# A change to a kernel

A Trainium2 kernel in raw Bass. Each change is traced through the code before it is run; then its result is given, and at the end why.

## The inputs

From the reference program:

~~~python
kernel_name = 'mk_adaln_d1_jaxref_r8_1d2f2d'
~~~

The reference program's inputs, by name, type and shape:

~~~text
L0_attn_tokens: float32 [32, 256, 128]
L0_attn_norm_w: float32 [128]
L0_attn_Wq: float32 [128, 1024]
L0_attn_Wkv: float32 [128, 2048]
L0_attn_Wout: float32 [1024, 128]
L0_attn_Wg: float32 [128, 16]
L0_ffn_Wg: float32 [128, 512]
L0_ffn_bg: float32 [512]
L0_ffn_Wu: float32 [128, 512]
L0_ffn_bu: float32 [512]
L0_ffn_Wd: float32 [512, 128]
L0_ffn_bd: float32 [128]
L0_ffn_Wq: float32 [128, 512]
L0_ffn_keys: float32 [4, 64, 2, 64]
L0_ffn_down_embed: float32 [512, 128]
L0_ffn_up_embed: float32 [512, 128]
L0_c: float32 [32, 128]
L0_wmod: float32 [128, 768]
~~~

## The kernel

This version passes the check below. Parts that the changes do not touch are left out, as marked.

~~~python
import concourse.bass as bass
from concourse import mybir
from contextlib import ExitStack
F32 = mybir.dt.float32
F32R = mybir.dt.float32r
ALU = mybir.AluOpType
ACT = mybir.ActivationFunctionType
AX_X = mybir.AxisListType.X
B, N, D = 32, 256, 128
P = 128
TB = N // P
H, DH = 16, 64
NP = H // 2
DI = H * DH
BLOCKS = TB * (TB + 1) // 2
SW = BLOCKS * P
F = 512
FC = F // P
NE = 512
EC = NE // P
RH, NK, KD, TK = 4, 64, 64, 8
NX = NE // NK
NCAND = 20
SCALE = float(DH) ** -0.5
GV = 2 * DI
VCUT = (0, 4, 10, H)
NV = len(VCUT) - 1
LN_EPS = 1e-5
RMS_EPS = 2.0 ** -23
MASKED = -1e30
LARGEST = 3e38
NW = 4
BANK = 512
NMOD = 7
SHARED = (1, 3, 5, 7)
SA, CA, GA, GD, GB, COL = range(NMOD - 1)
def program(nc, x, norm_w, Wq, Wkv, Wout, Wgate, fWg, fbg, fWu, fbu, fWd, fbd, fWq, keys,
            down, up, cond, wmod, out):
    ctx = ExitStack()
    with ctx:
        def sb(name, shape, dt=F32):
            return ctx.enter_context(nc.sbuf_tensor(name, shape, dt))
        def sem(name):
            return ctx.enter_context(nc.semaphore(name))
        ident = sb("ident", [P, P])
# ... lines 46 to 54 left out
        w_d = sb("w_d", [P, FC, D])
        w_up = sb("w_up", [P, EC, D])
        def parts(name, shape):
            return sb(name + "_high", shape, F32R), sb(name + "_low", shape, F32R)
# ... lines 59 to 77 left out
        mods_dram = nc.dram_tensor("mods_dram", [B, NMOD * D], F32, kind="Internal").ap()
# ... lines 79 to 95 left out
        qk = sb("qk", [P, 4, 2 * N])
# ... lines 97 to 110 left out
        h2T = parts("h2T", [P, N])
        sh = sb("sh", [P, TB, 2 * RH, NK])
        ex = sb("ex", [P, TB, 2 * RH, NK])
# ... lines 114 to 117 left out
        top8 = sb("top8", [P, TB, RH, TK])
        zz = sb("zz", [P, TB, RH])
        rz = sb("rz", [P, TB, RH])
        fsum = sb("fsum", [P, TB, RH, NX, NK])
        fexp = sb("fexp", [P, TB, RH, NE])
        junk = sb("junk", [P, NE])
        wsum = sb("wsum", [P, TB, NE])
        tot = sb("tot", [P, TB])
        u_sb = sb("u_sb", [P, FC, N])
        g_t = sb("g_t", [P, FC, N])
        d_t = sb("d_t", [P, TB, NE])
        eT = sb("eT", [P, TB, EC, P])
        yo = sb("yo", [P, TB, D])
        spare1 = fsum[:, :, :, :, :].rearrange("p k h i j -> p (k h i j)")
        w_qkv = spare1[:, 0:3 * DI + H]
        spare2 = fexp[:, :, :, :].rearrange("p k h e -> p (k h e)")
        w_g, w_u, w_down, w_sim = (spare2[:, n * F:(n + 1) * F] for n in range(4))
        pS = ctx.enter_context(nc.psum_tensor("pS", [P, 2, 2, BANK], F32))
        pW = [ctx.enter_context(nc.psum_tensor(f"pW{n}", [P, BANK], F32)) for n in range(NW)]
        load_c, load_wmod, load_bd, load_nw = sem("load_c"), sem("load_wmod"), sem("load_bd"), sem("load_nw")
        load_q, load_k, load_gv, load_keys = sem("load_q"), sem("load_k"), sem("load_gv"), sem("load_keys")
        load_down, load_w = sem("load_down"), sem("load_w")
        nwq_ready, qkv_high, qkv_low = sem("nwq_ready"), sem("qkv_high"), sem("qkv_low")
        const_pool, const_dve = sem("const_pool"), sem("const_dve")
        su_pe, su_act, su_dve = sem("su_pe"), sem("su_act"), sem("su_dve")
        mods_stored = sem("mods_stored")
        per = {}
        def ev(name, n):
            s = sem(name)
            per[name] = (s, n)
            return name
        def at(name, batch, k):
            return batch * per[name][1] + k
        def S(name):
            return per[name][0]
        x_loaded, res_loaded = ev("x_loaded", 16), ev("res_loaded", 16)
        col_loaded = ev("col_loaded", 16)
        modA_loaded, modB_loaded, modC_loaded = ev("modA_loaded", 16), ev("modB_loaded", 16), ev("modC_loaded", 16)
        out_stored = ev("out_stored", 16)
# ... lines 157 to 163 left out
        t_full, pT_ready = ev("t_full", NP), ev("pT_ready", NP)
        coef_ready = ev("coef_ready", NP)
        xT_high, h2T_high, h2T_mod = ev("xT_high", 1), ev("h2T_high", 1), ev("h2T_mod", 1)
# ... lines 167 to 169 left out
        top_d_ready, tops_ready = ev("top_d_ready", 1), ev("tops_ready", 1)
        cand_ready, rz_ready = ev("cand_ready", 1), ev("rz_ready", 1)
        f_ready = [ev(f"f{k}_ready", 1) for k in range(TB)]
# ... lines 173 to 178 left out
        eo_ready = [ev(f"eo{k}_ready", 1) for k in range(TB)]
        y_gated = ev("y_gated", 1)
        order = [("V", 0, 0), ("QK", 2, 0), ("QK", 3, 0), ("V", 3, 0), ("PV", 6, -1), ("GU", 1, -2),
                 ("PV", 7, -1), ("D", 0, -2), ("V", 1, 0), ("D", 1, -2), ("GU", 2, -2), ("op", 0, -1),
                 ("PV", 0, 0), ("PV", 1, 0), ("QK", 4, 0), ("GU", 3, -2), ("QK", 5, 0), ("V", 4, 0),
                 ("hT", 0, -1), ("PV", 2, 0), ("QK", 6, 0), ("V", 2, 0), ("sim", 0, -1), ("V", 5, 0),
                 ("QK", 7, 0), ("PV", 3, 0), ("sim", 1, -1), ("ET", 0, -2), ("PV", 4, 0), ("PV", 5, 0),
                 ("xT", 0, 1), ("ET", 1, -2), ("y", 0, -2), ("GU", 0, -1), ("QK", 0, 1), ("QK", 1, 1)]
        assert len(order) % NW == 0, len(order)
        bank_of, off_of, place, count = {}, {}, {}, {}
        for n, (name, k, off) in enumerate(order):
            key = (n % NW, off)
            bank_of[name, k], off_of[name, k] = n % NW, off
            place[name, k] = count.get(key, 0)
            count[key] = place[name, k] + 1
        work_full = {key: ev(f"work_full{key[0]}_{key[1] + 2}", n) for key, n in count.items()}
        work_free = {key: ev(f"work_free{key[0]}_{key[1] + 2}", n) for key, n in count.items()}
        class Work:
            def __init__(self, eng, i):
                self.eng, self.i = eng, i
            def live(self, off):
                return not isinstance(self.i, int) or 0 <= self.i + off < B
            def has(self, name, k=0):
                return self.live(off_of[name, k])
            def key(self, name, k):
                return bank_of[name, k], off_of[name, k]
            def batch(self, name, k=0):
                return self.i + off_of[name, k]
            def bank(self, name, k=0):
                return pW[bank_of[name, k]]
            def before(self, name, k):
                mine = [j for j in order if bank_of[j[0], j[1]] == bank_of[name, k]]
                n = [j[:2] for j in mine].index((name, k))
                for back in range(1, 4 * len(mine)):
                    turns, m = divmod(n - back, len(mine))
                    pn, pk, off = mine[m]
                    if self.live(turns + off):
                        return pn, pk, turns + off
                return None
            def wait_free(self, name, k=0, after=(), off=None):
                need = {}
                prev = self.before(name, k)
                for pn, pk, turn in [(*j, off) for j in after] + ([prev] if prev else []):
                    key = self.key(pn, pk)
                    need[key] = max(need.get(key, (turn, 0)), (turn, place[pn, pk] + 1))
                for key, (turn, n) in need.items():
                    e = work_free[key]
                    self.eng.wait_ge(S(e), at(e, self.i + turn, n))
            def filled(self, ins, name, k=0):
                ins.then_inc(S(work_full[self.key(name, k)]), 1)
            def wait_full(self, name, k=0, b=None):
                e = work_full[self.key(name, k)]
                self.eng.wait_ge(S(e), at(e, self.batch(name, k) if b is None else b, place[name, k] + 1))
            def release(self, ins, name, k=0):
                ins.then_inc(S(work_free[self.key(name, k)]), 1)
            def wait_released(self, name, k=0, b=None):
                e = work_free[self.key(name, k)]
                self.eng.wait_ge(S(e), at(e, self.batch(name, k) if b is None else b, place[name, k] + 1))
        def cols_of(k):
            return slice(k * P, (2 * k + 1) * P)
        def den(p):
            return pS[:, p % 2, :, SW:SW + TB]
        def run(eng, body, first=3, tail=1):
            for i in range(-1, first):
                body(i)
            with eng.Fori(first, B - tail) as i:
                body(i)
            for i in range(B - tail, B + 2):
                body(i)
        block = ctx.enter_context(nc.Block())
        @block.sync
        def _(sp):
            sp.dma_start(x_in[:, :, :], x[0:1].rearrange("o (k p) d -> p (o k) d", p=P)).then_inc(S(x_loaded), 16)
            sp.dma_start(nw[:, :], norm_w.rearrange("(d o) -> d o", o=1), allow_slow_non_contiguous=True).then_inc(load_nw, 16)
            for a in range(2):
                sp.dma_start(fwq_sb[:, :, a, :], fWq[:, a * RH * KD:(a + 1) * RH * KD].rearrange("d (h n) -> d h n", h=RH)).then_inc(load_keys, 16)
# ... lines 255 to 262 left out
            sp.dma_start(w_u[:, :], fWu).then_inc(load_w, 16)
            sp.dma_start(b_g[:, :], fbg.rearrange("(c p) -> p c", p=P), allow_slow_non_contiguous=True).then_inc(load_w, 16)
            sp.dma_start(b_u[:, :], fbu.rearrange("(c p) -> p c", p=P), allow_slow_non_contiguous=True).then_inc(load_w, 16)
            sp.dma_start(w_d[:, :, :], fWd.rearrange("(c p) n -> p c n", p=P)).then_inc(load_w, 16)
            sp.dma_start(w_up[:, :, :], up.rearrange("(c p) n -> p c n", p=P)).then_inc(load_w, 16)
            def load_modA(b):
                sp.dma_start(modA[:, :, :].rearrange("p m d -> p (m d)"),
                             mods_dram[bass.ds(b, 1), SA * D:(CA + 1) * D].broadcast_to([P, 2 * D])).then_inc(S(modA_loaded), 16)
            def body(i):
                w = Work(sp, i)
# ... lines 273 to 280 left out
                if w.live(0):
# ... lines 282 to 284 left out
                    if w.live(-1):
                        sp.wait_ge(S(h2T_high), at(h2T_high, i - 1, 1))
                    sp.dma_start(col[:, :], mods_dram[bass.ds(i, 1), COL * D:(COL + 2) * D].rearrange("o (d m) -> d (o m)", m=2)).then_inc(S(col_loaded), 16)
                if w.live(-2):
# ... lines 289 to 301 left out
        def _(pool):
# ... lines 303 to 323 left out
            def body(i):
                w = Work(pool, i)
                f, g = i - 1, i - 2
                def candidates():
                    if w.live(-2):
                        pool.wait_ge(S(tops_ready), at(tops_ready, g, 1))
                        kh = TB * RH
                        tx, ty = tops[:, 0], tops[:, 1]
                        c = cand[:, :, :, :].rearrange("p k h n -> p (k h) n")
                        nc.gpsimd.tensor_tensor(c[:, :, 0:8], ty, tx[:, :, 0:1].broadcast_to([P, kh, 8]), ALU.mult)
                        nc.gpsimd.tensor_tensor(c[:, :, 8:12], ty[:, :, 0:4], tx[:, :, 1:2].broadcast_to([P, kh, 4]), ALU.mult)
                        nc.gpsimd.tensor_tensor(c[:, :, 12:16].rearrange("p n (a b) -> p n a b", a=2),
                                                tx[:, :, 2:4].unsqueeze(3).broadcast_to([P, kh, 2, 2]),
                                                ty[:, :, 0:2].unsqueeze(2).broadcast_to([P, kh, 2, 2]), ALU.mult)
                        nc.gpsimd.tensor_tensor(c[:, :, 16:20], tx[:, :, 4:8], ty[:, :, 0:1].broadcast_to([P, kh, 4]),
                                                ALU.mult).then_inc(S(cand_ready), 1)
                def products(k):
                    if w.live(-2):
                        for h in range(RH):
                            ins = nc.gpsimd.tensor_tensor(
                                fsum[:, k, h], ex[:, k, h, 0:NX].unsqueeze(2).broadcast_to([P, NX, NK]),
                                ex[:, k, RH + h, :].unsqueeze(1).broadcast_to([P, NX, NK]), ALU.mult)
                        ins.then_inc(S(f_ready[k]), 1)
# ... lines 347 to 352 left out
                def add_heads(k):
                    if w.live(-2):
                        pool.wait_ge(S(pool_sum[k]), at(pool_sum[k], g, 1))
                        for h in range(0, RH, 2):
                            ins = nc.gpsimd.tensor_tensor(fexp[:, k, h, :], fexp[:, k, h, :], fexp[:, k, h + 1, :], ALU.add)
                        ins.then_inc(S(pool_sum[k]), 1)
                        pool.wait_ge(S(pool_sum[k]), at(pool_sum[k], g, 2))
                        nc.gpsimd.tensor_tensor(wsum[:, k, :], fexp[:, k, 0, :], fexp[:, k, 2, :], ALU.add).then_inc(S(wsum_ready[k]), 1)
                def fold(k):
                    if w.live(-2):
                        pool.wait_ge(S(tot_ready[k]), at(tot_ready[k], g, 1))
                        apart()
                        nc.gpsimd.tensor_scalar(wsum[:, k, NE - 1:NE], wsum[:, k, NE - 1:NE], tot[:, k:k + 1], float(RH),
                                                ALU.subtract, ALU.add).then_inc(S(pool_sum[k]), 1)
                        pool.wait_ge(S(pool_sum[k]), at(pool_sum[k], g, 3))
                        w.wait_released("D", k, g)
                        nc.gpsimd.tensor_tensor(d_t[:, k, :], d_t[:, k, :], wsum[:, k, :], ALU.mult).then_inc(S(eo_ready[k]), 1)
                def rstd1():
                    if w.live(1):
                        pool.wait_ge(S(rstd1_in), at(rstd1_in, i + 1, 1))
                        apart()
                        nc.gpsimd.tensor_scalar(ve1[:, :], mv1[:, :, 1], LN_EPS, None, ALU.add).then_inc(S(pool_chain1), 1)
                        pool.wait_ge(S(pool_chain1), at(pool_chain1, i + 1, 1))
                        nc.gpsimd.tensor_tensor(rs1[:, :], ve1[:, :], expo[:, :], ALU.pow).then_inc(S(rstd1_out), 1)
                def rms1():
                    if w.live(1):
                        pool.wait_ge(S(rstd1_in), at(rstd1_in, i + 1, 2))
                        apart()
                        nc.gpsimd.tensor_scalar(me1[:, :], ms1[:, :], 1.0 / D, RMS_EPS, ALU.mult, ALU.add).then_inc(S(pool_chain1), 1)
                        pool.wait_ge(S(pool_chain1), at(pool_chain1, i + 1, 2))
                        nc.gpsimd.tensor_tensor(rr1[:, :], me1[:, :], expo[:, :], ALU.pow).then_inc(S(rstd1_out), 1)
                def rstd2():
                    if w.live(-1):
                        pool.wait_ge(S(rstd2_in), at(rstd2_in, f, 1))
                        apart()
                        nc.gpsimd.tensor_scalar(ve2[:, :], mv2[:, :, 1], LN_EPS, None, ALU.add).then_inc(S(pool_chain2), 1)
                        pool.wait_ge(S(pool_chain2), at(pool_chain2, f, 1))
                        nc.gpsimd.tensor_tensor(rs2[:, :], ve2[:, :], expo[:, :], ALU.pow).then_inc(S(rstd2_out), 1)
                def add_bias():
                    if w.live(-2):
                        w.wait_released("op", 0, g)
                        pool.wait_ge(S(modB_loaded), at(modB_loaded, g, 16))
                        if w.live(-3):
                            w.wait_released("y", 0, g - 1)
                        nc.gpsimd.tensor_tensor(x2g[:, :, :], x2[:, :, :], modB[:, 1:2, :].broadcast_to([P, TB, D]),
                                                ALU.add).then_inc(S(x2g_ready), 1)
                candidates()
                products(0)
                products(1)
                weigh(0)
                add_bias()
                add_heads(0)
                fold(0)
                rstd2()
                weigh(1)
                rstd1()
                add_heads(1)
                rms1()
                fold(1)
# ... lines 412 to 415 left out
        def _(act):
            act.dma_start(c_sb[:, :], cond).then_inc(load_c, 16)
            act.dma_start(wmod_sb[:, :], wmod).then_inc(load_wmod, 16)
            act.dma_start(bd_sb[:, :], fbd.rearrange("(o d) -> o d", o=1).broadcast_to([B, D])).then_inc(load_bd, 16)
            act.wait_ge(load_c, 16)
            nc.scalar.activation(c_th[:, :], c_sb[:, :], ACT.Tanh, scale=0.5).then_inc(su_act, 1)
            def prepare():
                act.wait_ge(su_pe, 6)
                nc.scalar.copy(w_sim[:, 0:RH * NK], pS[:, 0, 0, 0:RH * NK])
                nc.scalar.copy(w_sim[:, RH * NK:2 * RH * NK], pS[:, 0, 1, 0:RH * NK]).then_inc(su_act, 1)
                act.wait_ge(load_gv, 32)
                nc.scalar.activation(s_qkv[0][:, GV:], w_qkv[:, GV:], ACT.Copy, scale=nw[:, 0:1]).then_inc(qkv_high, 1)
                act.wait_ge(su_pe, 7)
                nc.scalar.copy(w_down[:, :], pS[:, 1, 0, :]).then_inc(su_act, 1)
            def body(i):
                w = Work(act, i)
                f, g = i - 1, i - 2
                def evacuate(dst, src, name, k=0):
                    w.wait_full(name, k)
                    w.release(nc.scalar.copy(dst, src), name, k)
                def weighted(p):
                    if w.has("PV", p):
                        evacuate(aoT[:, p, :], w.bank("PV", p)[:, 0:N], "PV", p)
                def copy_transposes(p, off):
                    if w.live(off):
                        b = i + off
                        act.wait_ge(S(t_full), at(t_full, b, p + 1))
                        nc.scalar.copy(pT[:, p % 2], pS[:, p % 2, :, 0:SW]).then_inc(S(pT_ready), 1)
                def exp_scores(p):
                    if w.live(0):
                        act.wait_ge(S(max_ready), at(max_ready, i, p + 1))
                        for h in range(2):
                            for k in range(TB):
# ... lines 449 to 451 left out
                def scale_head(p):
                    if w.live(0):
                        act.wait_ge(S(coef_ready), at(coef_ready, i, p + 1))
                        for k in range(TB):
                            ins = nc.scalar.activation(p_sb[:, p % 2, 1, cols_of(k)], pS[:, p % 2, 1, cols_of(k)], ACT.Copy, scale=coef[:, p % 2, 1, k:k + 1])
                        ins.then_inc(S(p1_ready), 1)
                def queries(p):
                    if w.has("QK", p):
                        evacuate(qk[:, p % 4, :], w.bank("QK", p)[:, :], "QK", p)
                def values(n):
                    if w.has("V", n):
                        k, c = divmod(n, NV)
                        heads = slice(VCUT[c] * DH, VCUT[c + 1] * DH)
                        w.wait_full("V", n)
                        bank = w.bank("V", n)
                        first = 0
                        if c == 0:
                            first = H
                            if k == 0 and w.live(-1):
                                act.wait_ge(S(coef_ready), at(coef_ready, i - 1, NP))
                            nc.scalar.activation(g_th[:, k, :], bank[:, 0:H], ACT.Tanh, scale=0.5)
                        w.release(nc.scalar.copy(v[:, k, heads], bank[:, first:first + heads.stop - heads.start]), "V", n)
                def down_tanh(k):
                    if w.has("D", k):
                        w.wait_full("D", k)
                        nc.scalar.activation(d_t[:, k, :], w.bank("D", k)[:, :], ACT.Tanh, scale=0.5).then_inc(S(d_act), 1)
                def gate_up(c):
                    if w.has("GU", c):
                        w.wait_full("GU", c)
                        bank = w.bank("GU", c)
                        nc.scalar.activation(g_t[:, c, :], bank[:, 0:N], ACT.Tanh, bias=b_gh[:, c:c + 1], scale=0.5)
                        nc.scalar.activation(u_sb[:, c, :], bank[:, N:2 * N], ACT.Identity,
                                             bias=b_u[:, c:c + 1]).then_inc(S(gu_act), 1)
                def expert_exp(k):
                    if w.live(-1):
                        w.wait_released("sim", k)
                        nc.scalar.activation(ex[:, k].rearrange("p h n -> p (h n)"), sh[:, k].rearrange("p h n -> p (h n)"),
                                             ACT.Exp)
                        if k == TB - 1:
                            act.wait_ge(S(top_d_ready), at(top_d_ready, f, 1))
                            if w.live(-2):
                                act.wait_ge(S(cand_ready), at(cand_ready, g, 1))
                            nc.scalar.activation(tops[:, :, :, :].rearrange("p a h n -> p (a h n)"), top_d[:, :, :, :].rearrange("p a h n -> p (a h n)"),
                                                 ACT.Exp).then_inc(S(tops_ready), 1)
                def total(k):
                    if w.live(-2):
                        act.wait_ge(S(wsum_ready[k]), at(wsum_ready[k], g, 1))
                        nc.scalar.activation(junk[:, :], wsum[:, k, :], ACT.Copy, accum_out=tot[:, k:k + 1]).then_inc(S(tot_ready[k]), 1)
                def rms_scale():
                    if w.live(1):
                        act.wait_ge(S(rstd1_out), at(rstd1_out, i + 1, 2))
                        for k in range(TB):
                            ins = nc.scalar.activation(xr[:, k, :], h1[:, k, :], ACT.Copy, scale=rr1[:, k:k + 1])
                        ins.then_inc(S(xr_ready), 1)
                def experts(k):
                    if w.has("ET", k):
                        evacuate(eT[:, k].rearrange("p c t -> p (c t)"), w.bank("ET", k)[:, :], "ET", k)
                def modulate_h():
                    if w.has("hT"):
                        w.wait_full("hT")
                        act.wait_ge(S(col_loaded), at(col_loaded, f, 16))
                        o = w.bank("hT")[:, 0:N]
                        nc.scalar.activation(o, o, ACT.Identity, bias=col[:, 0:1], scale=col[:, 1:2]).then_inc(S(h2T_mod), 1)
                def high_part(high, parts, name):
                    if w.has(name):
                        if name == "hT":
                            act.wait_ge(S(h2T_mod), at(h2T_mod, f, 1))
                        else:
                            w.wait_full(name)
                        nc.scalar.copy(parts[0][:, :], w.bank(name)[:, 0:N]).then_inc(S(high), 1)
                copy_transposes(7, -1)
                queries(2)
                values(0)
                queries(3)
                exp_scores(0)
                weighted(6)
                values(3)
                gate_up(1)
                exp_scores(1)
                weighted(7)
                down_tanh(0)
                scale_head(1)
                copy_transposes(0, 0)
# ... lines 535 to 592 left out
        def _(dve):
# ... lines 594 to 681 left out
            def body(i):
# ... lines 683 to 716 left out
                def gated_down(k):
                    if w.has("D", k):
                        dve.wait_ge(S(d_act), at(d_act, w.batch("D", k), k + 1))
                        ins = nc.vector.scalar_tensor_tensor(out=d_t[:, k, :], in0=d_t[:, k, :], scalar=1.0, in1=w.bank("D", k)[:, :],
                                                             op0=ALU.add, op1=ALU.mult)
                        w.release(ins, "D", k)
                def bias_product(c):
                    if w.has("GU", c):
                        dve.wait_ge(S(gu_act), at(gu_act, w.batch("GU", c), c + 1))
                        nc.vector.scalar_tensor_tensor(out=w.bank("GU", c)[:, 0:N], in0=w.bank("GU", c)[:, 0:N], scalar=b_g[:, c:c + 1],
                                                       in1=u_sb[:, c, :], op0=ALU.add, op1=ALU.mult).then_inc(S(gu_prod), 1)
                def gate_product(c):
                    if w.has("GU", c):
                        dve.wait_ge(S(gu_prod), at(gu_prod, w.batch("GU", c), c + 1))
                        w.release(nc.vector.scalar_tensor_tensor(out=g_t[:, c, :], in0=g_t[:, c, :], scalar=1.0, in1=w.bank("GU", c)[:, 0:N],
                                                                 op0=ALU.add, op1=ALU.mult), "GU", c)
                def low_part(high, parts, name):
                    if w.has(name):
                        dve.wait_ge(S(high), at(high, w.batch(name), 1))
                        w.release(nc.vector.tensor_tensor(parts[1][:, :], w.bank(name)[:, 0:N], parts[0][:, :], ALU.subtract), name)
# ... lines 737 to 761 left out
                def ln2_modulate():
                    if w.live(-1):
                        dve.wait_ge(S(rstd2_out), at(rstd2_out, f, 1))
                        for k in range(TB):
                            ins = nc.vector.tensor_scalar(h2[:, k, :], x2[:, k, :], mv2[:, k, 0:1], rs2[:, k:k + 1], ALU.subtract, ALU.mult)
                        ins.then_inc(S(h2_ready), 1)
                def shift(k):
                    if w.has("sim", k):
                        w.wait_full("sim", k)
                        sim = w.bank("sim", k)[:, :].rearrange("p (a h n) -> p a h n", a=2, n=NK)
                        heads = slice(k * RH, (k + 1) * RH)
                        apart()
                        for a in range(2):
                            for h in range(RH):
                                ins = nc.vector.max(top_s[:, a, k * RH + h, :], sim[:, a, h, :])
                        link(ins, head_chain, f)
                        w.release(nc.vector.tensor_tensor(sh[:, k].rearrange("p (a h) n -> p a h n", a=2), sim,
                                                          top_s[:, :, heads, 0:1].broadcast_to([P, 2, RH, NK]), ALU.subtract), "sim", k)
                        if k == TB - 1:
                            nc.vector.tensor_tensor(top_d[:, :, :, :], top_s[:, :, :, :], top_s[:, :, :, 0:1].broadcast_to([P, 2, TB * RH, TK]),
                                                    ALU.subtract).then_inc(S(top_d_ready), 1)
                            done(head_chain)
                def thresholds():
                    if w.live(-2):
                        dve.wait_ge(S(cand_ready), at(cand_ready, g, 1))
                        apart()
                        for kk in range(TB):
                            for h in range(RH):
                                ins = nc.vector.max(top8[:, kk, h, :], cand[:, kk, h, :])
                        link(ins, tail_chain, g)
                        link(nc.vector.reduce_sum(zz[:, :, :], top8[:, :, :, :], AX_X), tail_chain, g)
                        nc.vector.reciprocal(rz[:, :, :], zz[:, :, :]).then_inc(S(rz_ready), 1)
                        done(tail_chain)
                def choose(k, half):
                    if w.live(-2):
                        if k == 0 and half == 0:
                            dve.wait_ge(S(rz_ready), at(rz_ready, g, 1))
                        dve.wait_ge(S(f_ready[k]), at(f_ready[k], g, 1))
                        for h in range(half * RH // 2, (half + 1) * RH // 2):
                            ins = nc.vector.tensor_scalar(fexp[:, k, h, :], fsum[:, k, h].rearrange("p i j -> p (i j)"),
                                                          top8[:, k, h, TK - 1:TK], rz[:, k, h:h + 1], ALU.is_ge, ALU.mult)
                        if half == 1:
                            ins.then_inc(S(masks_ready), 1)
                def finish():
                    if w.has("y"):
                        w.wait_full("y")
                        dve.wait_ge(S(modC_loaded), at(modC_loaded, g, 16))
                        o = w.bank("y")[:, 0:N].rearrange("p (k d) -> p k d", k=TB)
                        nc.vector.tensor_tensor(o, o, modC[:, 0:1, :].broadcast_to([P, TB, D]), ALU.mult).then_inc(S(y_gated), 1)
                        dve.wait_ge(S(y_gated), at(y_gated, g, 1))
                        dve.wait_ge(S(x2g_ready), at(x2g_ready, g, 1))
                        if w.live(-3):
                            dve.wait_ge(S(out_stored), at(out_stored, g, 0))
                        w.release(nc.vector.tensor_tensor(yo[:, :, :], o, x2g[:, :, :], ALU.add), "y")
                thresholds()
                row_max(0)
                choose(0, 0)
                choose(0, 1)
                row_max(1)
                normalise(0)
                bias_product(1)
                gate_product(1)
                normalise(1)
                gated_down(0)
                choose(1, 0)
                gated_down(1)
                row_max(2)
# ... lines 829 to 861 left out
        def _(pe):
            mm, tp = nc.tensor.matmul, nc.tensor.transpose
            pe.wait_ge(const_pool, 2)
            pe.wait_ge(su_dve, 2)
            tp(pW[0][:, 0:B], c_silu[:, :], ident[0:B, 0:B]).then_inc(su_pe, 1)
# ... lines 867 to 892 left out
            def mm3(o, lhs, rhs):
                mm(o, lhs[0], rhs[0], start=True, stop=False)
                mm(o, lhs[0], rhs[1], start=False, stop=False)
                return mm(o, lhs[1], rhs[0], start=False, stop=True)
            def cols(parts, lo, hi):
                return parts[0][:, lo:hi], parts[1][:, lo:hi]
            def body(i):
# ... lines 900 to 918 left out
                def project_v(n):
                    if w.has("V", n):
                        k, c = divmod(n, NV)
                        lo = GV + (H + VCUT[c] * DH if c else 0)
                        hi = GV + H + VCUT[c + 1] * DH
                        if isinstance(i, int) and i == 0:
                            pe.wait_ge(qkv_low, 3)
                        w.wait_free("V", n)
                        w.filled(mm3(w.bank("V", n)[:, 0:hi - lo], cols(xT, k * P, (k + 1) * P), cols(s_qkv, lo, hi)), "V", n)
# ... lines 928 to 940 left out
                def transpose_scores(p, off):
                    if w.live(off):
                        pe.wait_ge(S(p_ready), at(p_ready, i + off, p + 1))
                        if p in SHARED:
                            pe.wait_ge(S(p1_ready), at(p1_ready, i + off, SHARED.index(p) + 1))
                        for h in range(2):
                            for b in range(BLOCKS):
                                ins = tp(pS[:, p % 2, h, b * P:(b + 1) * P], p_sb[:, p % 2, h, b * P:(b + 1) * P], ident[:, :])
                        ins.then_inc(S(t_full), 1)
                def weigh_values(p):
                    if w.has("PV", p):
                        if 2 * p in VCUT:
                            for k in range(TB):
                                w.wait_released("V", k * NV + VCUT.index(2 * p))
                        pe.wait_ge(S(pT_ready), at(pT_ready, w.batch("PV", p), p + 1))
                        w.wait_free("PV", p)
                        bank = w.bank("PV", p)
                        for h in range(2):
                            hd = slice((2 * p + h) * DH, (2 * p + h + 1) * DH)
                            mm(bank[h * DH:(h + 1) * DH, 0:N], v[:, 0, hd], pT[:, p % 2, h, 0:2 * P],
                               start=True, stop=False, skip_group_check=True)
                        for h in range(2):
                            hd = slice((2 * p + h) * DH, (2 * p + h + 1) * DH)
                            ins = mm(bank[h * DH:(h + 1) * DH, P:N], v[:, 1, hd], pT[:, p % 2, h, 2 * P:3 * P],
                                     start=False, stop=True, skip_group_check=True)
                        w.filled(ins, "PV", p)
                def transpose_x():
                    if w.has("xT"):
                        pe.wait_ge(S(xr_ready), at(xr_ready, i + 1, 1))
                        transpose_rows("xT", xr)
                def transpose_h():
                    if w.has("hT"):
                        pe.wait_ge(S(h2_ready), at(h2_ready, f, 1))
                        if isinstance(i, int) and i == 1:
                            pe.wait_ge(const_pool, 4)
                        transpose_rows("hT", h2)
                def project_out():
                    if w.has("op"):
                        w.wait_released("PV", NP - 1, f)
                        if isinstance(i, int) and i == 1:
                            pe.wait_ge(const_dve, 1)
                        w.wait_free("op")
                        for k in range(TB):
# ... lines 984 to 986 left out
                        w.filled(ins, "op")
                def similarity(k):
                    if w.has("sim", k):
                        if k == 0:
                            w.wait_released("hT")
                        w.wait_free("sim", k)
                        w.filled(mm3(w.bank("sim", k)[:, :], cols(h2T, k * P, (k + 1) * P), cols(s_sim, 0, 2 * RH * NK)), "sim", k)
                def project_down(k):
                    if w.has("D", k):
                        w.wait_free("D", k)
                        w.filled(mm3(w.bank("D", k)[:, :], cols(h2T, k * P, (k + 1) * P), cols(s_down, 0, NE)), "D", k)
                def gate_up(c):
                    if w.has("GU", c):
                        w.wait_free("GU", c)
                        bank = w.bank("GU", c)
                        mm3(bank[:, 0:N], cols(s_g, c * P, (c + 1) * P), cols(h2T, 0, N))
                        w.filled(mm3(bank[:, N:2 * N], cols(s_u, c * P, (c + 1) * P), cols(h2T, 0, N)), "GU", c)
                def transpose_experts(k):
                    if w.has("ET", k):
                        pe.wait_ge(S(eo_ready[k]), at(eo_ready[k], g, 1))
                        w.wait_free("ET", k)
                        for c in range(EC):
                            ins = tp(w.bank("ET", k)[:, c * P:(c + 1) * P], d_t[:, k, c * P:(c + 1) * P], ident[:, :])
                        w.filled(ins, "ET", k)
                def project_ffn(k):
                    if w.has("y"):
                        if k == 0:
                            w.wait_free("y", 0, after=[("GU", c) for c in range(FC)], off=-2)
                        o = w.bank("y")[:, k * D:(k + 1) * D]
                        for c in range(FC):
                            mm(o, g_t[:, c, k * P:(k + 1) * P], w_d[:, c, :], start=c == 0, stop=False)
                        w.wait_released("ET", k)
                        for c in range(EC):
                            ins = mm(o, eT[:, k, c, :], w_up[:, c, :], start=False, stop=c == EC - 1)
                        if k == TB - 1:
                            w.filled(ins, "y")
                project_v(0)
                scores(0)
                transpose_scores(7, -1)
                project_qk(2)
                project_qk(3)
                project_v(3)
                scores(1)
                weigh_values(6)
                gate_up(1)
                weigh_values(7)
                project_down(0)
                project_v(1)
                transpose_scores(0, 0)
# ... lines 1036 to 1079 left out
_INS = ['L0_attn_tokens', 'L0_attn_norm_w', 'L0_attn_Wq', 'L0_attn_Wkv', 'L0_attn_Wout', 'L0_attn_Wg', 'L0_ffn_Wg',
        'L0_ffn_bg', 'L0_ffn_Wu', 'L0_ffn_bu', 'L0_ffn_Wd', 'L0_ffn_bd', 'L0_ffn_Wq', 'L0_ffn_keys', 'L0_ffn_down_embed',
        'L0_ffn_up_embed', 'L0_c', 'L0_wmod']
def kernel(**inputs):
# ... lines 1084 to 1089 left out
    for name in _INS:
        a = _np.ascontiguousarray(inputs[name])
        arrays[f"in_{name}"] = a
        args.append(nc.dram_tensor(f"in_{name}", a.shape, _mybir.dt.from_np(a.dtype), kind="ExternalInput").ap())
    out = nc.dram_tensor("out", (B, N, D), _mybir.dt.float32, kind="ExternalOutput").ap()
# ... lines 1095 to 1098 left out
~~~

## The check

Each version is built for the chip and then run in the instruction-level simulator with its race detector on. The run must end, and the outputs must be finite and agree with the reference within bounds. A version can fail by a data race, a semaphore race, a deadlock, NaN or inf, wrong values, a read of memory that it has not written, or a refusal by the build. The simulator fills memory that was never written with NaN and refuses most reads of bytes that still belong to an earlier tile. The race detector takes semaphore waits and drains, with what follows from them, as order. Queue order serves between TensorE's matmuls and transposes, except in the row-tile case below; on another engine it does not order a compute instruction's write after an earlier compute instruction's read, whatever the distance. It also counts as data races, when nothing orders them, two engines on one PSUM bank and 32-partition quadrant, reads included; two matmuls from different row tiles of one tiling mode into one bank and quadrant; and two Pool instructions in which different Q7 cores both read or both write the same 16 partitions, the cores being counted from each operand's start partition. A wait on an engine's compute instruction covers its earlier compute instructions. Most reads of SBUF or PSUM bytes last written under another tensor's name are refused, padding included.

## Change 1, to the kernel above

~~~diff
--- before.py
+++ after.py
@@ -127,6 +127,7 @@
         g_t = sb("g_t", [P, FC, N])
         d_t = sb("d_t", [P, TB, NE])
         eT = sb("eT", [P, TB, EC, P])
+        left = sb("left", [P, TB, RH])
         yo = sb("yo", [P, TB, D])
         spare1 = fsum[:, :, :, :, :].rearrange("p k h i j -> p (k h i j)")
         w_qkv = spare1[:, 0:3 * DI + H]
@@ -141,6 +142,13 @@
         const_pool, const_dve = sem("const_pool"), sem("const_dve")
         su_pe, su_act, su_dve = sem("su_pe"), sem("su_act"), sem("su_dve")
         mods_stored = sem("mods_stored")
+        pick_ready = [sem(f"pick{k}_ready") for k in range(TB)]
+        diag_ready = [sem(f"diag{k}_ready") for k in range(TB)]
+        turned_full = [sem(f"turned{k}_full") for k in range(TB)]
+        mixed_ready = [sem(f"mixed{k}_ready") for k in range(TB)]
+        product_link, fix_link = sem("product_link"), sem("fix_link")
+        drain_full = [sem(f"drain_full{n}") for n in range(NW)]
+        drain_free = [sem(f"drain_free{n}") for n in range(NW)]
         per = {}
         def ev(name, n):
             s = sem(name)
@@ -193,6 +201,14 @@
             count[key] = place[name, k] + 1
         work_full = {key: ev(f"work_full{key[0]}_{key[1] + 2}", n) for key, n in count.items()}
         work_free = {key: ev(f"work_free{key[0]}_{key[1] + 2}", n) for key, n in count.items()}
+        A, Z = B - 2, B - 1
+        drain = [("GU", 1, A, 2), ("PV", 6, Z, 3), ("PV", 7, Z, 0), ("D", 0, A, 1), ("op", 0, Z, 3), ("D", 1, A, 2), ("GU", 2, A, 0),
+                 ("GU", 3, A, 1), ("ET", 0, A, 2), ("hT", 0, Z, 3), ("sim", 0, Z, 0), ("sim", 1, Z, 2), ("ET", 1, A, 3), ("y", 0, A, 1),
+                 ("GU", 0, Z, 3), ("GU", 1, Z, 0), ("D", 0, Z, 2), ("D", 1, Z, 1), ("GU", 2, Z, 3), ("ET", 0, Z, 2), ("GU", 3, Z, 0),
+                 ("ET", 1, Z, 1), ("y", 0, Z, 3)]
+        drained = {}
+        for name, k, b, n in drain:
+            drained[name, k, b] = n, sum(1 for job in drained.values() if job[0] == n) + 1
         class Work:
             def __init__(self, eng, i):
                 self.eng, self.i = eng, i
@@ -204,8 +220,11 @@
                 return bank_of[name, k], off_of[name, k]
             def batch(self, name, k=0):
                 return self.i + off_of[name, k]
+            def drained(self, name, k, b):
+                return drained.get((name, k, b)) if isinstance(b, int) else None
             def bank(self, name, k=0):
-                return pW[bank_of[name, k]]
+                job = self.drained(name, k, self.batch(name, k))
+                return pW[job[0] if job else bank_of[name, k]]
             def before(self, name, k):
                 mine = [j for j in order if bank_of[j[0], j[1]] == bank_of[name, k]]
                 n = [j[:2] for j in mine].index((name, k))
@@ -216,6 +235,17 @@
                         return pn, pk, turns + off
                 return None
             def wait_free(self, name, k=0, after=(), off=None):
+                job = self.drained(name, k, self.batch(name, k))
+                if job:
+                    for pn, pk in after:
+                        self.wait_released(pn, pk, self.i + off)
+                    n, count_n = job
+                    if count_n > 1:
+                        self.eng.wait_ge(drain_free[n], count_n - 1)
+                    else:
+                        pn, pk, turn = [j for m, j in enumerate(order) if m % NW == n and j[2] <= 0][-1]
+                        self.wait_released(pn, pk, B - 1 + turn)
+                    return
                 need = {}
                 prev = self.before(name, k)
                 for pn, pk, turn in [(*j, off) for j in after] + ([prev] if prev else []):
@@ -225,19 +255,35 @@
                     e = work_free[key]
                     self.eng.wait_ge(S(e), at(e, self.i + turn, n))
             def filled(self, ins, name, k=0):
-                ins.then_inc(S(work_full[self.key(name, k)]), 1)
+                job = self.drained(name, k, self.batch(name, k))
+                ins.then_inc(drain_full[job[0]] if job else S(work_full[self.key(name, k)]), 1)
             def wait_full(self, name, k=0, b=None):
+                b = self.batch(name, k) if b is None else b
+                job = self.drained(name, k, b)
+                if job:
+                    self.eng.wait_ge(drain_full[job[0]], job[1])
+                    return
                 e = work_full[self.key(name, k)]
-                self.eng.wait_ge(S(e), at(e, self.batch(name, k) if b is None else b, place[name, k] + 1))
+                self.eng.wait_ge(S(e), at(e, b, place[name, k] + 1))
             def release(self, ins, name, k=0):
-                ins.then_inc(S(work_free[self.key(name, k)]), 1)
+                job = self.drained(name, k, self.batch(name, k))
+                ins.then_inc(drain_free[job[0]] if job else S(work_free[self.key(name, k)]), 1)
             def wait_released(self, name, k=0, b=None):
+                b = self.batch(name, k) if b is None else b
+                job = self.drained(name, k, b)
+                if job:
+                    self.eng.wait_ge(drain_free[job[0]], job[1])
+                    return
                 e = work_free[self.key(name, k)]
-                self.eng.wait_ge(S(e), at(e, self.batch(name, k) if b is None else b, place[name, k] + 1))
+                self.eng.wait_ge(S(e), at(e, b, place[name, k] + 1))
         def cols_of(k):
             return slice(k * P, (2 * k + 1) * P)
         def den(p):
             return pS[:, p % 2, :, SW:SW + TB]
+        def diag(b, k):
+            return qk[:, 2 * (b - A) + k, :].rearrange("p (h t) -> p h t", h=RH)
+        def turned(b, k):
+            return pS[:, b - A, k, :]
         def run(eng, body, first=3, tail=1):
             for i in range(-1, first):
                 body(i)
@@ -396,6 +442,20 @@
                             w.wait_released("y", 0, g - 1)
                         nc.gpsimd.tensor_tensor(x2g[:, :, :], x2[:, :, :], modB[:, 1:2, :].broadcast_to([P, TB, D]),
                                                 ALU.add).then_inc(S(x2g_ready), 1)
+                if isinstance(i, int) and i == B:
+                    add_bias()
+                    candidates()
+                    products(0)
+                    products(1)
+                    rstd2()
+                    return
+                if isinstance(i, int) and i > B:
+                    pool.wait_ge(S(rz_ready), at(rz_ready, A, 1))
+                    candidates()
+                    pool.wait_ge(pick_ready[1], RH)
+                    products(1)
+                    add_bias()
+                    return
                 candidates()
                 products(0)
                 products(1)
@@ -485,6 +545,8 @@
                 def expert_exp(k):
                     if w.live(-1):
                         w.wait_released("sim", k)
+                        if isinstance(i, int) and i == B:
+                            act.wait_ge(S(f_ready[k]), at(f_ready[k], g, 1))
                         nc.scalar.activation(ex[:, k].rearrange("p h n -> p (h n)"), sh[:, k].rearrange("p h n -> p (h n)"),
                                              ACT.Exp)
                         if k == TB - 1:
@@ -519,6 +581,41 @@
                         else:
                             w.wait_full(name)
                         nc.scalar.copy(parts[0][:, :], w.bank(name)[:, 0:N]).then_inc(S(high), 1)
+                def diagonals(k):
+                    act.wait_ge(S(rz_ready), at(rz_ready, g, 1))
+                    for h in range(RH):
+                        ins = nc.scalar.activation(diag(g, k)[:, h, :], ident[:, :], ACT.Copy, scale=rz[:, k, h:h + 1])
+                    ins.then_inc(diag_ready[k], 1)
+                if isinstance(i, int) and i == B:
+                    gate_up(1)
+                    copy_transposes(7, -1)
+                    weighted(6)
+                    weighted(7)
+                    diagonals(0)
+                    diagonals(1)
+                    down_tanh(0)
+                    down_tanh(1)
+                    gate_up(2)
+                    gate_up(3)
+                    experts(0)
+                    modulate_h()
+                    high_part(h2T_high, h2T, "hT")
+                    expert_exp(0)
+                    experts(1)
+                    expert_exp(1)
+                    gate_up(0)
+                    return
+                if isinstance(i, int) and i > B:
+                    gate_up(1)
+                    down_tanh(0)
+                    down_tanh(1)
+                    gate_up(2)
+                    diagonals(0)
+                    diagonals(1)
+                    experts(0)
+                    gate_up(3)
+                    experts(1)
+                    return
                 copy_transposes(7, -1)
                 queries(2)
                 values(0)
@@ -813,6 +910,88 @@
                         if w.live(-3):
                             dve.wait_ge(S(out_stored), at(out_stored, g, 0))
                         w.release(nc.vector.tensor_tensor(yo[:, :, :], o, x2g[:, :, :], ALU.add), "y")
+                def products(k):
+                    dve.wait_ge(S(tops_ready), at(tops_ready, g, 1))
+                    for h in range(RH):
+                        ins = nc.vector.tensor_tensor(fsum[:, k, h], ex[:, k, h, 0:NX].unsqueeze(2).broadcast_to([P, NX, NK]),
+                                                      ex[:, k, RH + h, :].unsqueeze(1).broadcast_to([P, NX, NK]), ALU.mult)
+                    ins.then_inc(product_link, 1)
+                    dve.wait_ge(product_link, 1)
+                def pick(k, h):
+                    if g == A or k == 1:
+                        dve.wait_ge(S(f_ready[k]), at(f_ready[k], g, 1))
+                    dve.wait_ge(S(rz_ready), at(rz_ready, g, 1))
+                    row = fsum[:, k, h].rearrange("p i j -> p (i j)")
+                    nc.vector.scalar_tensor_tensor(out=fexp[:, k, h, :], in0=row, scalar=top8[:, k, h, TK - 1:TK], in1=row,
+                                                   op0=ALU.is_ge, op1=ALU.mult, accum_out=left[:, k, h:h + 1]).then_inc(pick_ready[k], 1)
+                def rest_to_last(k):
+                    seen = (g - A) * (RH + 1)
+                    dve.wait_ge(pick_ready[k], seen + RH)
+                    nc.vector.tensor_tensor(left[:, k, :], zz[:, k, :], left[:, k, :], ALU.subtract).then_inc(fix_link, 1)
+                    dve.wait_ge(fix_link, (g - A) * TB + k + 1)
+                    last = fexp[:, k, :, NE - 1]
+                    nc.vector.tensor_tensor(last, last, left[:, k, :], ALU.add).then_inc(pick_ready[k], 1)
+                def mix(k):
+                    w.wait_released("ET", k)
+                    dve.wait_ge(turned_full[k], g - A + 1)
+                    o = eT[:, k].rearrange("p c t -> p (c t)")
+                    nc.vector.tensor_tensor(o, o, turned(g, k), ALU.mult).then_inc(mixed_ready[k], 1)
+                if isinstance(i, int) and i == B:
+                    bias_product(1)
+                    gate_product(1)
+                    thresholds()
+                    pick(0, 0)
+                    pick(0, 1)
+                    pick(0, 2)
+                    gated_down(0)
+                    pick(0, 3)
+                    rest_to_last(0)
+                    gated_down(1)
+                    pick(1, 0)
+                    ln2_stats()
+                    pick(1, 1)
+                    bias_product(2)
+                    gate_product(2)
+                    ln2_modulate()
+                    bias_product(3)
+                    gate_product(3)
+                    pick(1, 2)
+                    low_part(h2T_high, h2T, "hT")
+                    pick(1, 3)
+                    rest_to_last(1)
+                    mix(0)
+                    shift(0)
+                    shift(1)
+                    mix(1)
+                    finish()
+                    bias_product(0)
+                    gate_product(0)
+                    return
+                if isinstance(i, int) and i > B:
+                    products(0)
+                    bias_product(1)
+                    gate_product(1)
+                    gated_down(0)
+                    thresholds()
+                    pick(0, 0)
+                    pick(0, 1)
+                    pick(0, 2)
+                    pick(0, 3)
+                    rest_to_last(0)
+                    gated_down(1)
+                    pick(1, 0)
+                    pick(1, 1)
+                    pick(1, 2)
+                    pick(1, 3)
+                    rest_to_last(1)
+                    bias_product(2)
+                    gate_product(2)
+                    mix(0)
+                    bias_product(3)
+                    gate_product(3)
+                    mix(1)
+                    finish()
+                    return
                 thresholds()
                 row_max(0)
                 choose(0, 0)
@@ -1003,7 +1182,10 @@
                         w.filled(mm3(bank[:, N:2 * N], cols(s_u, c * P, (c + 1) * P), cols(h2T, 0, N)), "GU", c)
                 def transpose_experts(k):
                     if w.has("ET", k):
-                        pe.wait_ge(S(eo_ready[k]), at(eo_ready[k], g, 1))
+                        if isinstance(i, int) and i >= B:
+                            w.wait_released("D", k, g)
+                        else:
+                            pe.wait_ge(S(eo_ready[k]), at(eo_ready[k], g, 1))
                         w.wait_free("ET", k)
                         for c in range(EC):
                             ins = tp(w.bank("ET", k)[:, c * P:(c + 1) * P], d_t[:, k, c * P:(c + 1) * P], ident[:, :])
@@ -1020,6 +1202,70 @@
                             ins = mm(o, eT[:, k, c, :], w_up[:, c, :], start=False, stop=c == EC - 1)
                         if k == TB - 1:
                             w.filled(ins, "y")
+                def turn_weights(k):
+                    seen = (g - A) * (RH + 1)
+                    pe.wait_ge(S(pT_ready), at(pT_ready, Z, NP - 1 + g - A))
+                    pe.wait_ge(diag_ready[k], g - A + 1)
+                    o = turned(g, k)
+                    for h in range(RH):
+                        pe.wait_ge(pick_ready[k], seen + h + 1)
+                        for c in range(EC - 1):
+                            mm(o[:, c * P:(c + 1) * P], fexp[:, k, h, c * P:(c + 1) * P], diag(g, k)[:, h, :],
+                               start=h + c == 0, stop=h == RH - 1, skip_group_check=True)
+                    pe.wait_ge(pick_ready[k], seen + RH + 1)
+                    for h in range(RH):
+                        ins = mm(o[:, (EC - 1) * P:], fexp[:, k, h, (EC - 1) * P:], diag(g, k)[:, h, :],
+                                 start=False, stop=h == RH - 1, skip_group_check=True)
+                    ins.then_inc(turned_full[k], 1)
+                def project_gated():
+                    w.wait_free("y", 0, after=[("GU", c) for c in range(FC)], off=-2)
+                    for k in range(TB):
+                        o = w.bank("y")[:, k * D:(k + 1) * D]
+                        for c in range(FC):
+                            mm(o, g_t[:, c, k * P:(k + 1) * P], w_d[:, c, :], start=k + c == 0, stop=False, skip_group_check=True)
+                def project_up(k):
+                    pe.wait_ge(mixed_ready[k], g - A + 1)
+                    o = w.bank("y")[:, k * D:(k + 1) * D]
+                    for c in range(EC):
+                        ins = mm(o, eT[:, k, c, :], w_up[:, c, :], start=False, stop=c == EC - 1, skip_group_check=True)
+                    if k == TB - 1:
+                        w.filled(ins, "y")
+                if isinstance(i, int) and i == B:
+                    gate_up(1)
+                    transpose_scores(7, -1)
+                    weigh_values(6)
+                    weigh_values(7)
+                    project_down(0)
+                    project_out()
+                    project_down(1)
+                    gate_up(2)
+                    turn_weights(0)
+                    gate_up(3)
+                    transpose_experts(0)
+                    transpose_h()
+                    similarity(0)
+                    similarity(1)
+                    turn_weights(1)
+                    transpose_experts(1)
+                    project_gated()
+                    project_up(0)
+                    project_up(1)
+                    gate_up(0)
+                    return
+                if isinstance(i, int) and i > B:
+                    gate_up(1)
+                    project_down(0)
+                    project_down(1)
+                    gate_up(2)
+                    transpose_experts(0)
+                    turn_weights(0)
+                    gate_up(3)
+                    transpose_experts(1)
+                    turn_weights(1)
+                    project_gated()
+                    project_up(0)
+                    project_up(1)
+                    return
                 project_v(0)
                 scores(0)
                 transpose_scores(7, -1)
~~~

### Trace

1. Hunks in order.
   - New SBUF `left` [P,2,4], 32 bytes per partition.
   - 18 plain semaphores: pick, diag, turned, mixed, two links, and `drain_full`/`drain_free` for four banks.
   - `A, Z = B-2, B-1` = 30, 31. A `drain` list of 23 jobs gets its own bank and turn.
   - `Work` methods divert drained jobs to `drain_*`.
   - `diag(b,k)` lies in `qk`; `turned(b,k)` lies in `pS[:, b-A, k]`.
   - Pool, ACT, DVE and PE each get separate bodies for i = 32 and i = 33.
   - `expert_exp` gains a wait on `f_ready[k]`. `transpose_experts` waits for D's release instead of `eo_ready`.

2. Which jobs does the table divert, and can a wrong iteration hit it? `drained` returns None unless the batch is an int, so the Fori trips are untouched. At i = 31, offset -1 gives batch 30 and offset -2 gives 29. The table holds batch 30 only for jobs of offset -2 (GU1–3, D, ET, y), which run at i = 32, and batch 31 for the rest. GU0 of 30 runs at i = 31 on the old semaphores. Inside a method the name `drained` resolves to the enclosing dict, not to the method, because class scope is not searched.

3. Do the PE orders match the bank turns?
   - Bank 0: PV7, GU2, sim0 (Z), GU1 Z, GU3 Z.
   - Bank 1: D0, GU3, y, D1 Z, ET1 Z.
   - Bank 2: GU1, D1, ET0, sim1, D0 Z, ET0 Z.
   - Bank 3: PV6, op, hT, ET1, GU0 Z, GU2 Z, y Z.

   The PE bodies issue GU1, PV6, PV7, D0, op, D1, GU2, GU3, ET0, hT, sim0, sim1, ET1, y, GU0, then GU1, D0, D1, GU2, ET0, GU3, ET1, y. Each bank sees its list order, and each fill waits `drain_free[n] >= count-1`, so counts cannot be met by a later job.

4. The first turn on each bank waits the last order entry with offset <= 0 at i = 31. Bank 0: y, batch 29. Bank 1: GU0, batch 30. Bank 2: sim1, batch 30 (xT, offset 1, is not live at 31). Bank 3: ET1, batch 29. None is in the table, so the old semaphores are read, and all four jobs ran. For y at i = 32, `after` GU0 of batch 30 uses the old semaphore and GU1–3 use the new ones. That agrees with step 2.

5. Is `qk` free for the diagonals? ACT issues `copy_transposes(7, -1)` before the diagonals, waiting `t_full` of batch 31 at 8. PE reaches that transpose after all of its scores, whose slots are p % 4, since the QK jobs run at offset 0 or 1. The scores lines are left out, but their reads are PE work issued earlier in the i = 31 body, and the wait covers earlier PE instructions. A uses slots 0–1 and Z slots 2–3, so Z does not overwrite A.

6. Is `pS` free for `turned`? A uses `pS[:,0]` after `pT_ready` 7 of batch 31, the copy of p = 6. Z uses `pS[:,1]` after 8, the copy of p = 7. The `den` columns 384–385 of the same banks feed normalisation (left out), which `p_ready` puts before the transpose. DVE reads `turned` only after `turned_full`. No bank of either half is reused afterwards.

7. Accumulation bits. The first matmul of `turn_weights` has `start=h + c == 0`, and the rest have `start=False`. The Trainium skill's PSUM page states that a first_mm clears the bits of the whole 2 KiB bank on the quadrants written, and that matmuls without it overwrite where the bit is clear. So c = 1, 2 and c = 3 at h = 0 overwrite, and later heads add. `project_gated` starts only at k + c == 0: columns 128–255 find clear bits, and `project_up` then adds. The output spans 128 partitions, so all four quadrants are covered.

8. Arithmetic. The old path forms the sum over heads of mask·fsum·rz and adds RH − tot to expert 511. The new one puts (zz − masked sum) into column 511 per head, and the diagonal scales by rz. Summed over heads, that adds RH − tot. The weights arrive as [expert, token], matching `eT`, and `mix` multiplies after the transpose instead of before. `accum_out` is taken to sum the output; the Trainium skill does not give the reduction operator of this builder call. The Z products for k = 0 move to DVE, but one fp32 product per element against Pool-made `cand` thresholds gives the same rounding.

9. DVE reuse hazards.
   - `pick` for A writes `fexp` after `f_ready[k]`, and Pool's earlier reads precede that increment.
   - `rest_to_last` waits `pick_ready[k] >= seen+4` (4, then 9), so the four picks and `left` have landed. `fix_link` reaches 1, 2, 3, 4 in the order of the calls.
   - The last-column add raises the pick count to 5. PE's c = 3 matmuls wait 5, while c = 0–2 read columns 0–383, disjoint from column 511.
   - Do Z's picks overwrite `fexp` or `left` still in use? `mix(k)` of A waits `turned_full[k] >= 1`, which follows PE's reads and the wait on 5.
   - `top8`, `zz`, `rz` for Z: the earlier DVE reads were waited. ACT's `rz` reads precede `tops_ready` of Z, which leads through Pool's `cand_ready` to `thresholds`.

10. Pool and `ex`. `expert_exp(k)` for Z waits `f_ready[k]` of A, so Pool's reads are done. At i = 33 `candidates` waits `rz_ready` of A, covering `cand`'s reads. `products(1)` waits `pick_ready[1] >= 4`, covering `fsum[1]`. DVE's `products(0)` overwrites `fsum[0]` after its own picks were waited, and `product_link` orders the new reads. `add_bias` moved to the front, so `x2`'s read for A precedes `f_ready`, which DVE awaits before `ln2_stats`.

11. Deadlock at i = 32? DVE `mix(0)` needs ET0, which needs D1 released by the earlier `gated_down(1)`. `turn_weights(0)` needs the diagonals, posted by ACT after `thresholds`. ACT `expert_exp(0)` needs `shift(0)`, after `mix(0)`, which depends only on ACT work before `expert_exp`. `experts(1)` follows and feeds `mix(1)`, issued after both shifts. `turn_weights(1)` needs `rest_to_last(1)`, which needs `low_part`, served by ACT before `expert_exp(0)`. PE's `similarity` is issued before that turn. y waits on GU3 and both mixes. At i = 33 GU3 follows turn 0, while DVE calls `bias_product(3)` after `mix(0)`, and ACT calls `experts(0)` before `gate_up(3)`. Both iterations drain.

12. Dropped increments: `masks_ready`, `pool_sum`, `wsum_ready`, `tot_ready` and `eo_ready` stop at batch 29. Their printed waiters sit in the skipped bodies, and `transpose_experts` switched waits. SP's body is partly left out, as are `ln2_stats`, `transpose_rows` and `link`/`done`; the verdict does not rest on them.

13. Operands. `mix` has one PSUM input. `pick` reads SBUF tensors starting at partition 0. All Pool operands are SBUF. The `eT` reuse for Z is closed by `wait_full("ET")`, filled after A's `project_up`.

14. No fault survives. The riskiest new access is PE writing weights into `pS` banks just vacated by softmax, closed by `pe.wait_ge(S(pT_ready), at(pT_ready, Z, NP - 1 + g - A))`. The residual doubt is hidden waits and the accumulator's meaning. The forecast is a pass.

Verdict before the run: it passes the check (chance of passing: 82 in 100).

### Result

The version passed the check. It also gave the right result on a Trainium2 chip.

## Why change 1 passed

A near version failed with a data race:

~~~text
RaceCondition: Single-core race (core 0)
READ(fsum) without proper synchronization with prior op WRITE(fsum) which is Pool instruction #1158, but this READ is only synchronized with Pool instructions through #1157.
Prior Instruction I-493 :  PL TensorTensor wait:S[pick1_ready]>=4 out=[dt.float32@fsum_set+2048:[[4096, 128], [1, 512]]] in=[dt.float32@ex_set+512:[[1024, 128], [1, 8], [0, 64]], dt.float32@ex_set+768:[[1024, 128], [0, 8], [1, 64]]] op=AluOpType.mult 
[cut]
~~~

From that version to this one:

~~~diff
--- before.py
+++ after.py
@@ -920,5 +920,5 @@
                 def pick(k, h):
                     if g == A or k == 1:
-                        dve.wait_ge(S(f_ready[k]), at(f_ready[k], g - Z + k if g == Z else g, 1))
+                        dve.wait_ge(S(f_ready[k]), at(f_ready[k], g, 1))
                     dve.wait_ge(S(rz_ready), at(rz_ready, g, 1))
                     row = fsum[:, k, h].rearrange("p i j -> p (i j)")
~~~

At i = 33 the products are split. DVE makes `fsum[:, 0]` itself and waits `product_link`, while Pool still writes `fsum[:, 1]` for batch Z = 31 in `products(1)`. The change breaks most easily where DVE's `pick(1, h)` reads that half.

The line that holds it is `dve.wait_ge(S(f_ready[k]), at(f_ready[k], g, 1))` under `if g == A or k == 1`. `f_ready[1]` has one increment per batch, so the wait asks for 31 + 1 = 32, which only Pool's batch-31 increment can bring. For k = 0 at Z Pool gives no increment, and the guard rightly skips the wait.

The near version asked for batch `g - Z + k`, which is 1 for k = 1, so the value was 2. DVE had already awaited 31 in the i = 32 body, so that wait ordered nothing new.

The message names the write: Pool #1158, `wait:S[pick1_ready]>=4`, output at `fsum_set+2048`, which is k = 1, h = 0. DVE was ordered only through #1157, likely the last instruction of `candidates`, reached through `cand_ready` and `thresholds`.

The deciding rule comes from the code and the message: a wait orders a read after a write only if its value needs an increment made by the writing instruction, by a later compute instruction of its engine, or by something itself ordered after that write. A skill page adds that engines synchronise only through semaphores.

The trace in hindsight. Steps 3, 4 and 11 carried the forecast: the recounted bank turns, first-turn waits and queue orders all agree with the code. Step 10 followed Pool's `products(1)` as a writer, with its wait on `pick_ready[1] >= 4`, but no step traced the later DVE reader at Z or its value of 32, which is the line the near run exposes. Step 8 took the accumulator to sum the output; the correct values settle that. Steps 5, 6 and 12 leaned on left-out lines (scores, normalise, the SP body); the clean run and the chip result remove those doubts for this version.

To carry over. When a peeled last iteration moves part of a producer's work to another engine, compute for each half the number the consumer waits for, and check that only the increment of that same batch can reach it.
